# First aggregation layer: edge-code index copies and code subtraction moved from GpSimd to ScalarE, interleaved with window eviction

A Trainium2 kernel in raw Bass, reviewed for correctness before it was run.

## The reference

~~~python
import numpy as np
import jax
import jax.numpy as jnp
def _softmax(x, axis=-1):
    return jax.nn.softmax(x, axis=axis)
def _gelu(x):
    return jax.nn.gelu(x, approximate=True)
def _silu(x):
    return jax.nn.silu(x)
def _sigmoid(x):
    return jax.nn.sigmoid(x)
def _layernorm(x, axis=-1, eps=1e-05):
    m = jnp.mean(x, axis=axis, keepdims=True)
    v = jnp.var(x, axis=axis, keepdims=True)
    return (x - m) / jnp.sqrt(v + eps)
def _scatter_add(tgt, idx, src, axis=0):
    return tgt.at[idx].add(src)
def _segment_sum(src, seg, n):
    return jax.ops.segment_sum(src, seg, n)
kernel_name = 'mk_gnn_preln_d2_gnn_r8_f19c20'
def setup_inputs(seed: int=0):
    np.random.seed(seed)
    _w = jnp.asarray
    def _rec_inputs():
        import jax
        import jax.numpy as jnp
        _gk = jax.random.key(seed)
        x = -0.000202 + 1 * jax.random.normal(jax.random.fold_in(_gk, 1), (6250, 128), jnp.float32)
        _s = jax.random.randint(jax.random.fold_in(_gk, 2), (100000,), 0, 6250, jnp.int32)
        _d = jax.random.randint(jax.random.fold_in(_gk, 3), (100000,), 0, 6250, jnp.int32)
        _loop = jnp.arange(6250, dtype=jnp.int32)
        src = jnp.concatenate([_s, _d, _loop])
        dst = jnp.concatenate([_d, _s, _loop])
        _o = jnp.argsort(dst, stable=True)
        src = src[_o]
        dst = dst[_o]
        edge_attr_64 = 0.000189758 + 1.00013 * jax.random.normal(jax.random.fold_in(_gk, 12), (206250, 64), jnp.float32)
        return (x, src, dst, edge_attr_64)
    x, src, dst, edge_attr_64 = _rec_inputs()
    def _L0_gnn_setup():
        import jax, jax.numpy as jnp
        import numpy as np
        N, E, IN, HID = (6250, 200000, 128, 128)
        def _gcn(x, W, b, src, dst, norm):
            h = x @ W
            msg = h[src] * norm[:, None]
            out = jax.ops.segment_sum(msg, dst, num_segments=N)
            return out + b
        key = jax.random.key(seed)
        k0, k1, k2, k3 = jax.random.split(key, 4)
        x = jax.random.normal(k0, (N, IN), dtype=jnp.float32)
        edges = jax.random.randint(k1, (2, E), 0, N, dtype=jnp.int64)
        W1 = jax.random.normal(k2, (IN, HID), dtype=jnp.float32) * (1.0 / np.sqrt(IN))
        b1 = jnp.zeros((HID,), jnp.float32)
        W2 = jax.random.normal(k3, (HID, IN), dtype=jnp.float32) * (1.0 / np.sqrt(HID))
        b2 = jnp.zeros((IN,), jnp.float32)
        return {'x': x, 'edges': edges, 'W1': W1, 'b1': b1, 'W2': W2, 'b2': b2}
    _L0_gnn_all = _L0_gnn_setup()
    _L0_gnn_in = {k: v for k, v in _L0_gnn_all.items() if k in ('W1', 'b1', 'W2', 'b2')}
    del _L0_gnn_all
    def _L1_gnn_setup():
        import jax, jax.numpy as jnp
        import numpy as np
        N_NODES = 6250
        N_EDGES = 100000
        N_GRAPHS = 64
        NEG_SLOPE = 0.01
        def leaky_relu(x):
            return jnp.where(x >= 0, x, NEG_SLOPE * x)
        key = jax.random.key(seed)
        ks = jax.random.split(key, 10)
        x = jax.random.normal(ks[0], (N_NODES, 128), dtype=jnp.float32)
        edge_index = jax.random.randint(ks[1], (2, N_EDGES), 0, N_NODES, dtype=jnp.int64)
        edge_attr = jax.random.normal(ks[2], (N_EDGES, 64), dtype=jnp.float32)
        u = jax.random.normal(ks[3], (N_GRAPHS, 64), dtype=jnp.float32)
        batch = jnp.sort(jax.random.randint(ks[4], (N_NODES,), 0, N_GRAPHS, dtype=jnp.int64))
        s1 = 1.0 / np.sqrt(256)
        w1 = jax.random.uniform(ks[5], (256, 256), jnp.float32, -s1, s1)
        b1 = jnp.zeros((256,), jnp.float32)
        w2 = jax.random.uniform(ks[6], (256, 256), jnp.float32, -s1, s1)
        b2 = jnp.zeros((256,), jnp.float32)
        w3 = jax.random.uniform(ks[7], (256, 128), jnp.float32, -s1, s1)
        b3 = jnp.zeros((128,), jnp.float32)
        return {'x': x, 'edge_index': edge_index, 'edge_attr': edge_attr, 'u': u, 'batch': batch, 'w1': w1, 'b1': b1, 'w2': w2, 'b2': b2, 'w3': w3, 'b3': b3}
    _L1_gnn_all = _L1_gnn_setup()
    _L1_gnn_in = {k: v for k, v in _L1_gnn_all.items() if k in ('u', 'w1', 'b1', 'w2', 'b2', 'w3', 'b3')}
    del _L1_gnn_all
    return {'x': x, 'src': src, 'dst': dst, 'edge_attr_64': edge_attr_64, 'L0_gnn_W1': _L0_gnn_in['W1'], 'L0_gnn_b1': _L0_gnn_in['b1'], 'L0_gnn_W2': _L0_gnn_in['W2'], 'L0_gnn_b2': _L0_gnn_in['b2'], 'L1_gnn_u': _L1_gnn_in['u'], 'L1_gnn_w1': _L1_gnn_in['w1'], 'L1_gnn_b1': _L1_gnn_in['b1'], 'L1_gnn_w2': _L1_gnn_in['w2'], 'L1_gnn_b2': _L1_gnn_in['b2'], 'L1_gnn_w3': _L1_gnn_in['w3'], 'L1_gnn_b3': _L1_gnn_in['b3']}
def reference(x, src, dst, edge_attr_64, L0_gnn_W1, L0_gnn_b1, L0_gnn_W2, L0_gnn_b2, L1_gnn_u, L1_gnn_w1, L1_gnn_b1, L1_gnn_w2, L1_gnn_b2, L1_gnn_w3, L1_gnn_b3):
    import jax
    import jax.numpy as jnp
    def _L0_gnn_ref(x, edges, W1, b1, W2, b2):
        import jax, jax.numpy as jnp
        import numpy as np
        N, E, IN, HID = (6250, 200000, 128, 128)
        def _gcn(x, W, b, src, dst, norm):
            h = x @ W
            msg = h[src] * norm[:, None]
            out = jax.ops.segment_sum(msg, dst, num_segments=N)
            return out + b
        self_loop = jnp.arange(N, dtype=edges.dtype)
        src = jnp.concatenate([edges[0], self_loop])
        dst = jnp.concatenate([edges[1], self_loop])
        deg = jax.ops.segment_sum(jnp.ones_like(dst, dtype=x.dtype), dst, num_segments=N)
        dis = jax.lax.rsqrt(jnp.maximum(deg, 1.0))
        norm = dis[src] * dis[dst]
        h = jax.nn.relu(_gcn(x, W1, b1, src, dst, norm))
        h = jax.nn.relu(_gcn(h, W2, b2, src, dst, norm))
        return (x + h) * 0.5
    def _L1_gnn_ref(x, edge_index, edge_attr, u, batch, w1, b1, w2, b2, w3, b3):
        import jax, jax.numpy as jnp
        import numpy as np
        N_NODES = 6250
        N_EDGES = 100000
        N_GRAPHS = 64
        NEG_SLOPE = 0.01
        def leaky_relu(x):
            return jnp.where(x >= 0, x, NEG_SLOPE * x)
        col = edge_index[1]
        agg = jax.ops.segment_sum(edge_attr, col, num_segments=x.shape[0])
        h = jnp.concatenate([x, agg, u[batch]], axis=1)
        h = leaky_relu(h @ w1 + b1)
        h = leaky_relu(h @ w2 + b2)
        return h @ w3 + b3
    edge_index = jnp.stack([src, dst])
    batch0 = jnp.zeros((6250,), jnp.int32)
    h = jnp.maximum(_layernorm(x, axis=-1), 0.0)
    x = x + _L0_gnn_ref(h, edge_index, L0_gnn_W1, L0_gnn_b1, L0_gnn_W2, L0_gnn_b2)
    h = jnp.maximum(_layernorm(x, axis=-1), 0.0)
    x = x + _L1_gnn_ref(h, edge_index, edge_attr_64, L1_gnn_u, batch0, L1_gnn_w1, L1_gnn_b1, L1_gnn_w2, L1_gnn_b2, L1_gnn_w3, L1_gnn_b3)
    return x
_drawn_inputs = setup_inputs
def setup_inputs(seed=0):
    import zlib
    import numpy as np
    out = dict(_drawn_inputs(seed))
    spreads = {'L0_gnn_b1': (0.0, 0.579),
     'L0_gnn_b2': (0.0, 0.332),
     'L1_gnn_b1': (0.0, 0.652),
     'L1_gnn_b2': (0.0, 0.1),
     'L1_gnn_b3': (0.0, 0.1)}
    factors = {}
    for name, (base, spread) in spreads.items():
        noise = np.random.default_rng([zlib.crc32(name.encode()), seed]).standard_normal(out[name].shape)
        drawn = base * np.exp(spread * noise) if base else spread * noise
        out[name] = jnp.asarray(drawn.astype(out[name].dtype))
    for name, factor in factors.items():
        out[name] = (out[name] * factor).astype(out[name].dtype)
    return out
~~~

## The kernel before

This version passed the check below.

Parts that the change does not touch are left out, as marked.

~~~python
from contextlib import ExitStack
import concourse.bass as bass
from concourse import mybir
ALU = mybir.AluOpType
ACT = mybir.ActivationFunctionType
AX = mybir.AxisListType
F32 = mybir.dt.float32
F16 = mybir.dt.float16
I32 = mybir.dt.int32
I16 = mybir.dt.int16
P = 128
N, F = 6250, 128
E = 206250
HI = -(-N // P)
NP = HI * P
TAIL = N - (HI - 1) * P
PN = 2
MV = PN * HI
WP = 4
WN = WP * PN
NW = NP // WN
GW = 8
UW = 4
UP = UW * WP
GU = GW // UW
GN = GW * WN
NG = NW // GW
BG = 7
NB = NG // BG
BN = BG * GN
HG = HI // BG
BP = BN // PN
TP = BP // 2
FETCHES = 2 * NB
AC = 10
AE = P * AC
AT = -(-E // AE)
OVER = AT * AE - E
AH = AT // 2
AW = 44
AQ = 3
AU = 6
AS = 3
AK = 512 // AH
TURNS = AT // (AQ * AU)
TA, TB_, TC_, TC = 2, 3, 7, 7
RB = 4
CR = 3
GB = 5
SPLIT = [(k, min(GB, HI - k)) for k in range(0, HI, GB)]
EF = 64
HOT = AQ * AC * AW + EF - AW
EC = E // P
ET = E - P * EC
EDGES = ((P, slice(0, EC)), (ET, slice(EC, EC + 1)))
PADC = 2
EP = E + P * PADC
SB = 7
SR = 150
NSR = E // SR
FAR = 1e6
CLIP = 1000
SC1 = 4096.0
TOP = 16384.0
EPS = 1e-5
ROUNDS = -(-E // P) + 1
AROUNDS = -(-NP // AW)
assert OVER % AC == 0 and 0 < OVER < AE and TURNS * AQ * AU == AT and TC == TURNS - 2 and AU % AS == 0
def build(nc, x, src, dst, attr, W1, b1, W2, b2, u, w1, c1, w2, c2, w3, c3, out):
    with ExitStack() as top:
        def sb(name, shape, dt, ctx=top):
            return ctx.enter_context(nc.sbuf_tensor(name, shape, dt))
        def ps(name, shape, ctx):
            return ctx.enter_context(nc.psum_tensor(name, shape, F32))
        def sem(name, ctx=top):
            return ctx.enter_context(nc.semaphore(name))
        def scratch(name, shape, dt):
            return nc.dram_tensor(name, shape, dt, kind="Internal").ap()
        ql_d = scratch("ql_d", (EP, 2), F32)
        first_d = scratch("first_d", (NP,), F32)
        dis_d = scratch("dis_d", (NP,), F32)
        hT_d = scratch("hT_d", (F, NP), F32)
        h1T_d = scratch("h1T_d", (F, NP), F32)
        adj_d = scratch("adj_d", (P, HI, NP), F16)
        ident = sb("ident", [P, P], F32)
        ones = sb("ones", [1, P], F32)
        dis = sb("dis", [P, HI], F32)
        pstart = sb("pstart", [TP, FETCHES], F32)
        pcode = sb("pcode", [TP, FETCHES], F32)
        rounds_i = sb("rounds_i", [1, 2], I32)
        iota_mv = sb("iota_mv", [P, MV], F16)
        iota_lo = sb("iota_lo", [P, P], F16)
        inv = sb("inv", [P, 1], F32)
        scale2 = sb("scale2", [P, 1], F32)
        inv2 = sb("inv2", [P, 1], F32)
        W1_sb = sb("W1_sb", [P, F], F32)
        agg = sb("agg", [EF, NP + AW], F32)
        b1_sb = sb("b1_sb", [P, 1], F32)
        class Chain:
            def __init__(self, eng, s):
                self.eng, self.s, self.n = eng, s, 0
            def step(self, ins):
                self.n += 1
                ins.then_inc(self.s, 1)
            def wait(self):
                self.eng.wait_ge(self.s, self.n)
            def link(self, ins):
                self.step(ins)
                self.wait()
            def reuse(self, k, depth):
                if k >= depth:
                    self.eng.wait_ge(self.s, self.n - depth + 1)
        start_1 = sb("start1", [TP, FETCHES], F32)
        start_i1 = sb("start_i1", [TP, 2, 2], I32)
        ql_1 = sb("ql1", [TP, 2, 2, P, 2], F32)
        s_start1 = sem("s_start1")
        indices1 = sem("indices1")
        fetched1 = [sem(f"fetched1_{h}") for h in range(2)]
        relative1 = sem("relative1")
        adj_ready = [sem(f"adj_ready{h}") for h in range(2)]
        s_gate = sem("s_gate")
        def gate(eng, s, value):
            eng.wait_ge(s, value)
            eng.sem_inc(s_gate, 1)
        def inverse_root(ch, y, root, d, t):
            ch.link(nc.vector.reciprocal(y, root))
            ch.link(nc.vector.tensor_tensor(t, y, y, ALU.mult))
            ch.link(nc.vector.tensor_tensor(t, t, d, ALU.mult))
            ch.link(nc.vector.tensor_scalar(t, t, -0.5, 1.5, ALU.mult, ALU.add))
            ch.link(nc.vector.tensor_tensor(y, y, t, ALU.mult))
        def fetch_codes(pool, start, start_i, ql, indices, fetched, r, i, h):
            nc.gpsimd.tensor_copy(start_i[:, h, :], start[:, bass.ds(i * 4 + 2 * h, 2)]).then_inc(indices, 1)
            gate(pool, indices, r * NB + i * 2 + (h + 1))
            for k in range(2):
                nc.gpsimd.indirect_dma_start(
                    out=ql[:, h, k, :, :].rearrange("p s t -> p (s t)"), out_offset=None, in_=ql_d,
                    in_offset=bass.IndirectOffsetOnAxis(ap=start_i[:, h, k:k + 1], axis=0)).then_inc(fetched[h], 16)
        def subtract_codes(pool, ql, fetched, relative, r, i, h):
            gate(pool, fetched[h], r * (NB // 2 * 32) + i * 32 + 32)
            nc.gpsimd.tensor_tensor(
                ql[:, h, :, :, 0], ql[:, h, :, :, 0],
                pcode[:, bass.ds(i * 4 + 2 * h, 2)].unsqueeze(2).to_broadcast([TP, 2, P]), ALU.subtract
            ).then_inc(relative, 1)
            gate(pool, relative, (r * NB + i * 2 + h) * 2 + 1)
            nc.gpsimd.tensor_scalar(ql[:, h, :, :, 0], ql[:, h, :, :, 0], float(CLIP), None, ALU.min
                                    ).then_inc(relative, 1)
        TB = 4
        NT = 4
        CW = NT * P
        BATCH = [(k, min(TB, HI - k)) for k in range(0, HI, TB)]
        def load_nodes(sp, tile, s):
            sp.dma_start(tile[:, 0:HI - 1, :], x[0:(HI - 1) * P, :].rearrange("(c p) f -> p c f", p=P)).then_inc(s, 16)
            sp.dma_start(tile[0:TAIL, HI - 1, :], x[(HI - 1) * P:N, :]).then_inc(s, 16)
        with ExitStack() as pre:
            adst = sb("adst", [AH, 2, AE], I32, pre)
            heads_i = sb("heads_i", [1, NSR], I32, pre)
            heads = sb("heads", [1, NSR], F32, pre)
        with ExitStack() as pre:
            src_i = sb("src_i", [P, EC + 1], I32, pre)
            dst_i = sb("dst_i", [P, EC + 1], I32, pre)
            hi_i = sb("hi_i", [P, EC + 1], I32, pre)
            ql = sb("ql", [P, EC + 1, 2], F32, pre)
        g_hi = sb("g_hi", [P, HI, F], F16)
        g_lo = sb("g_lo", [P, HI, F], F16)
# ... lines 165 to 168 left out
        with ExitStack() as ph:
# ... lines 170 to 278 left out
            AFILL = [(t, c, min(AK, AC - c)) for t in range(2) for c in range(0, AC, AK)]
# ... lines 280 to 286 left out
            def _(sp):
# ... lines 288 to 300 left out
                def load_unit(r, i, k):
                    n = (r * TURNS + i) * AU + k
                    if k == 0:
                        at = sp.value_load(at_i[0:1, bass.ds(i, 1)], min_val=0, max_val=E - AE)
                    gate(sp, s_summed, n + 1)
                    for q, m in ((0, 1), (1, AQ - 1)) if k == 0 else ((0, AQ),):
                        first = at if k == 0 and q == 0 else i * (AU * AQ * AE) + ((k * AQ + q) * AE - OVER)
                        sp.dma_start(arows[:, k, q:q + m, :, :].rearrange("p q c f -> p q (c f)"),
                                     attr[bass.ds(first, m * AE), :].rearrange("(q p c) f -> p q (c f)", q=m, p=P)
                                     ).then_inc(s_loaded[k], 16)
                with sp.Fori(0, TURNS - 1) as i:
                    for k in range(AU):
                        load_unit(0, i, k)
                rounds = attr_rounds(sp)
                with sp.Fori(0, rounds) as r:
                    start = first_turn(sp, r)
                    with sp.Fori(start, TURNS) as i:
                        for k in range(AU):
                            load_unit(r, i, k)
# ... lines 320 to 323 left out
            def _(pool):
                nc.gpsimd.iota(rel[:, :], [[1, P]], base=0, channel_multiplier=-1,
                               allow_small_or_imprecise_dtypes=True).then_inc(s_iota, 1)
                nc.gpsimd.memset(ones[:, :], 1.0).then_inc(s_iota, 1)
                nc.gpsimd.iota(tgt[:, :], [[P, HI]], base=0, channel_multiplier=1,
                               allow_small_or_imprecise_dtypes=True).then_inc(s_targets, 1)
                nc.gpsimd.memset(hot[:, :, :], 0.0).then_inc(s_const, 1)
                nc.gpsimd.iota(at_i[:, :], [[AU * AQ * AE, TURNS]], base=-OVER, channel_multiplier=0,
                               allow_small_or_imprecise_dtypes=True).then_inc(s_const, 1)
                nc.gpsimd.iota(iota_w[:, :], [[1, AW]], base=0, channel_multiplier=0,
                               allow_small_or_imprecise_dtypes=True).then_inc(s_const, 1)
                nc.gpsimd.iota(cap[:, :], [[AW, AROUNDS]], base=0, channel_multiplier=0,
                               allow_small_or_imprecise_dtypes=True).then_inc(s_const, 1)
                nc.gpsimd.memset(agg[:, :], 0.0).then_inc(s_const, 1)
                pool.wait_ge(s_const, 5)
                nc.gpsimd.memset(at_i[:, 0:1], 0).then_inc(s_const, 1)
                nc.gpsimd.memset(from_i[:, 1:AROUNDS], 0).then_inc(s_const, 1)
                nc.gpsimd.memset(from_i[:, 0:1], TURNS - 1).then_inc(s_const, 1)
                nc.gpsimd.memset(cnt[:, HI:HI + 1], float(E)).then_inc(s_targets, 1)
                nc.gpsimd.memset(half[:, :], NSR / 2.0 - 1.0).then_inc(s_targets, 1)
                nc.gpsimd.memset(qlpad[:, 0:PADC * 2:2], FAR).then_inc(s_pads, 1)
                nc.gpsimd.memset(qlpad[:, 1:PADC * 2:2], 0.0).then_inc(s_pads, 1)
                nc.gpsimd.iota(iota_mv[:, :], [[1, HI], [HI, PN]], base=0, channel_multiplier=0,
                               allow_small_or_imprecise_dtypes=True)
                nc.gpsimd.iota(iota_lo[:, :], [[1, P]], base=0, channel_multiplier=0,
                               allow_small_or_imprecise_dtypes=True)
                nc.gpsimd.iota(pcode[:, :], [[MV * TP, FETCHES]], base=0, channel_multiplier=MV,
                               allow_small_or_imprecise_dtypes=True)
                for k in range(HI):
                    if k % SB == 0:
                        pool.wait_ge(s_rows_i, k // SB + 1)
                    if k % SB == 0 and k >= RB * SB:
                        pool.wait_ge(s_recounted, k - (RB - 1) * SB)
                    nc.gpsimd.indirect_dma_start(
                        out=rows[:, k % (RB * SB), :], out_offset=None, in_=dst.rearrange("(r c) -> r c", c=SR),
                        in_offset=bass.IndirectOffsetOnAxis(ap=row_i[:, k:k + 1], axis=0)).then_inc(s_rows[k // SB], 16)
                pool.wait_ge(s_dis, 1)
                nc.gpsimd.tensor_scalar(sdis[:, :], dis[:, :], SC1, 0.0, ALU.mult, ALU.add).then_inc(s_sdis, 1)
                pool.wait_ge(s_firstT, 1)
                pool.dma_start(first_d.rearrange("(p c) -> p c", p=HI), firstT[:, :]).then_inc(s_first_d, 16)
                pool.wait_ge(s_first_d, 16)
                pool.dma_start(startT[:, :], first_d.rearrange("(k p) -> k p", k=FETCHES)).then_inc(s_startT, 16)
                pool.wait_ge(s_disT, 1)
                pool.dma_start(dis_d.rearrange("(p c) -> p c", p=HI), disT[:, :]).then_inc(s_first_d, 16)
                for q, (k, n) in enumerate(SPLIT):
                    pool.wait_ge(s_hi, q + 1)
                    nc.gpsimd.tensor_tensor(g_lo[:, k:k + n, :], scaled[:, q % 2, 0:n, :], g_hi[:, k:k + n, :],
                                            ALU.subtract).then_inc(s_lo, 1)
                pool.wait_ge(s_bound, 3)
                nc.gpsimd.partition_all_reduce(bound[:, :], bound[:, :], P, bass.bass_isa.ReduceOp.max
                                               ).then_inc(s_bound, 1)
                pool.wait_ge(s_pstart, 1)
# ... lines 376 to 382 left out
            def _(dve):
                ch = Chain(dve, s_dve)
                def make_hot(r, i, k):
                    n = (r * TURNS + i) * AU + k
                    dve.wait_ge(s_summed, n + 4)
                    nc.vector.tensor_tensor(
                        hot[:, k % AS, 0:AQ * AC * AW].rearrange("p (e n) -> p e n", n=AW),
                        iota_w[:, :].unsqueeze(1).to_broadcast([P, AQ * AC, AW]),
                        relT[:, bass.ds((i * AU + k) * AQ, AQ), :].rearrange("p q c -> p (q c)")
                        .unsqueeze(2).to_broadcast([P, AQ * AC, AW]), ALU.is_equal).then_inc(s_hot, 1)
                def add_unit(r, i, k):
                    n = (r * TURNS + i) * AU + k
                    at = [dve.value_load(base_i[0:1, bass.ds((i * AU + k) * AQ + q, 1)], min_val=0, max_val=NP)
                          for q in range(AQ)]
                    dve.wait_ge(s_summed, n + (AU + 1))
                    for q in range(AQ):
                        dve.wait_ge(s_moved, n * AQ + (q + AS * AQ))
                        nc.vector.tensor_tensor(agg[:, bass.ds(at[q], AW)], agg[:, bass.ds(at[q], AW)],
                                                agg_p[0:EF, k % AS, q * EF:q * EF + AW], ALU.add).then_inc(s_moved, 1)
                def unit(i, k):
# ... lines 403 to 539 left out
            def _(act):
# ... lines 541 to 594 left out
                def keep(i):
                    k, n = BATCH[i]
                    act.wait_ge(s_turned, i + 1)
                    if i >= 2:
                        act.wait_ge(s_hT[i % 2], 16 * (i // 2))
                    nc.scalar.copy(hT[:, i % 2, 0:n * P], tp[:, i % 2, 0:n * P]).then_inc(s_kept, 1)
                    act.wait_ge(s_kept, i + 1)
                    act.dma_start(hT_d[:, k * P:(k + n) * P], hT[:, i % 2, 0:n * P]).then_inc(s_hT[i % 2], 16)
                for i, (k, n) in enumerate(BATCH):
# ... lines 604 to 612 left out
                    if i == 2:
                        act.wait_ge(s_pads, 2)
                        act.wait_ge(s_codes, 2)
                        act.dma_start(ql_d[0:P * EC, :].rearrange("(p c) t -> p (c t)", p=P),
                                      ql[:, 0:EC, :].rearrange("p c t -> p (c t)")).then_inc(s_stored, 16)
                        with nc.allow_non_contiguous_dma(reason="the last edges, one per partition"):
                            act.dma_start(ql_d[P * EC:E, :].rearrange("(p c) t -> p (c t)", c=1),
                                          ql[0:ET, EC, :]).then_inc(s_stored, 16)
                        act.dma_start(ql_d[E:EP, :].rearrange("(p c) t -> p (c t)", p=P), qlpad[:, :]
                                      ).then_inc(s_stored, 16)
                keep(len(BATCH) - 1)
                def scale(q):
# ... lines 625 to 631 left out
                    act.wait_ge(s_scaled, q + 1)
                    nc.scalar.copy(g_hi[:, k:k + n, :], scaled[:, q % 2, 0:n, :]).then_inc(s_hi, 1)
                act.wait_ge(s_norm_p, 1)
                nc.scalar.activation(norm[:, :], norm_p[:, :], ACT.Sqrt).then_inc(s_norm, 1)
# ... lines 636 to 723 left out
        def aggregate(layer, total):
            with ExitStack() as ph:
                start, start_i, ql = start_1, start_i1, ql_1
                code = sb(f"code{layer}", [P, 2, 2, BP, 2], F16, ph)
                st = sb(f"st{layer}", [P, 2, GU, UP, P], F16, ph)
                adj = adj_all[:, 0:2 * HI * BN].rearrange("p (b h n) -> p b h n", b=2, h=HI)
                mv = adj_all[:, 2 * HI * BN:2 * HI * BN + 2 * GU * UP * MV].rearrange(
                    "p (b u w n) -> p b u w n", b=2, u=GU, w=UP)
                win_p = ps(f"win_p{layer}", [P, 4, 512], ph)
                dense_p = ps(f"dense_p{layer}", [P, 2, 512], ph)
                code_p = ps(f"code_p{layer}", [P, 2, 2, TP], ph)
                if layer == 1:
                    s_start, indices, fetched, relative = s_start1, indices1, fetched1, relative1
                else:
                    s_start, indices, relative = (sem(f"{n}{layer}", ph) for n in ("s_start", "indices", "relative"))
                    fetched = [sem(f"fetched{layer}_{h}", ph) for h in range(2)]
                turned = sem(f"turned{layer}", ph)
                codes_ready = sem(f"codes_ready{layer}", ph)
                hot_ready = sem(f"hot_ready{layer}", ph)
                built = sem(f"built{layer}", ph)
                evicted = sem(f"evicted{layer}", ph)
                saved = sem(f"saved{layer}", ph)
                dense_done = sem(f"dense_done{layer}", ph)
                taken = sem(f"taken{layer}", ph)
                zeroed = sem(f"zeroed{layer}", ph)
                block = ph.enter_context(nc.Block())
                def either(eng, build):
                    rounds = load_rounds(eng)
                    if layer == 1:
                        build(eng, rounds)
                    else:
                        with eng.If(rounds > 1):
                            for h in range(2):
                                eng.wait_ge(adj_ready[h], 16)
                            build(eng, rounds)
                        with eng.Else():
                            eng.sem_inc(s_gate, 1)
                @block.gpsimd
                def _(pool):
                    def fetch(r, i, h):
                        gate(pool, turned, r * NB + i * 2 + (h + 1))
                        fetch_codes(pool, start, start_i, ql, indices, fetched, r, i, h)
                    def subtract(r, i, h):
                        subtract_codes(pool, ql, fetched, relative, r, i, h)
                    def next_round(r):
                        nc.gpsimd.tensor_scalar(start[:, :], start[:, :], float(P), float(E), ALU.add, ALU.min
                                                ).then_inc(s_start, 1)
                        gate(pool, s_start, r + 2)
                    def build_first(pool, rounds):
                        nc.gpsimd.memset(total[:, :], 0.0).then_inc(zeroed, 1)
                        with pool.Fori(0, rounds) as r:
                            with pool.Fori(0, NB // 2 - 1) as i:
                                for h in range(2):
                                    fetch(r, i + 1, h)
                                    subtract(r, i + 1, h)
                            next_round(r)
                            for h in range(2):
                                fetch(r + 1, 0, h)
                                subtract(r + 1, 0, h)
                    def build(pool, rounds):
                        nc.gpsimd.memset(total[:, :], 0.0).then_inc(zeroed, 1)
                        nc.gpsimd.tensor_copy(start[:, :], pstart[:, :]).then_inc(s_start, 1)
                        gate(pool, s_start, 1)
                        with pool.Fori(0, rounds) as r:
                            fetch(r, 0, 0)
                            with pool.Fori(0, NB // 2 - 1) as i:
                                fetch(r, i, 1)
                                subtract(r, i, 0)
                                fetch(r, i + 1, 0)
                                subtract(r, i, 1)
                            fetch(r, NB // 2 - 1, 1)
                            for h in range(2):
                                subtract(r, NB // 2 - 1, h)
                            next_round(r)
                    either(pool, build_first if layer == 1 else build)
                @block.vector
                def _(dve):
                    def group(r, b, j):
                        n = r * NW + b * (BG * GW) + j * GW
                        gate(dve, codes_ready, r * NB + b + 2)
                        for u in range(GU):
                            pairs = bass.ds(j * (GU * UP) + u * UP, UP)
                            dve.wait_ge(built, n + (u + 1) * UW)
                            for hot, iota, t, width in ((st, iota_lo, 1, P), (mv, iota_mv, 0, MV)):
                                ins = nc.vector.tensor_tensor(
                                    hot[:, bass.ds((b * BG + j) % 2, 1), u, :, :]
                                    .rearrange("p a w (n t) -> p (a w) n t", t=2),
                                    iota[:, :].rearrange("p (n t) -> p n t", t=2).unsqueeze(1)
                                    .to_broadcast([P, UP, width // 2, 2]),
                                    code[:, bass.ds(b % 2, 1), t, pairs, :].rearrange("p a w t -> p (a w) t")
                                    .unsqueeze(2).to_broadcast([P, UP, width // 2, 2]), ALU.is_equal)
                            ins.then_inc(hot_ready, 1)
                    def add_block(r, b):
                        dve.wait_ge(dense_done, r * NB + b + 2)
                        nc.vector.tensor_tensor(
                            total[:, bass.ds(b * BN, BN)], total[:, bass.ds(b * BN, BN)],
                            dense_p[:, bass.ds(b % 2, 1), 0:BN].rearrange("p b n -> p (b n)"), ALU.add
                        ).then_inc(taken, 1)
                    def build(dve, rounds):
                        dve.sem_inc(taken, 2)
                        with dve.Fori(0, rounds) as r:
                            with dve.Fori(0, 2) as b:
                                with dve.Fori(0, BG) as j:
                                    group(r, b, j)
                            dve.wait_ge(zeroed, 1)
                            with dve.Fori(2, NB) as b:
                                with dve.Fori(0, 2) as j:
                                    group(r, b, j)
                                add_block(r, b - 2)
                                with dve.Fori(2, BG) as j:
                                    group(r, b, j)
                            add_block(r, NB - 2)
                            add_block(r, NB - 1)
                    either(dve, build)
                @block.scalar
                def _(act):
                    def take_codes(r, b):
                        gate(act, turned, r * NB + b + 3)
                        gate(act, hot_ready, (r * NB + b) * (BG * GU) + 1)
                        nc.scalar.copy(
                            code[:, bass.ds(b % 2, 1), :, :, :].rearrange("p a t w d -> p (a t w) d"),
                            code_p[:, :, :, :].rearrange("p t k w -> p (t k w)").unsqueeze(2)
                            .to_broadcast([P, 2 * BP, 2])).then_inc(codes_ready, 1)
                    def evict_block(r, b):
                        with act.Fori(0, BG) as j:
                            for k in range(GW):
                                gate(act, built, r * NW + b * (BG * GW) + j * GW + (2 * GW + k + 1))
                                nc.scalar.copy(
                                    adj[:, bass.ds(b % 2, 1), :, bass.ds(j * GN + k * WN, WN)]
                                    .rearrange("p b h d -> p (b h) d"),
                                    win_p[:, k % 4, 0:WP * MV].rearrange("p (h d) -> p h d", d=WN)
                                ).then_inc(evicted, 1)
                        if layer == 1:
                            gate(act, saved, (r * NB + b) * 16 + 16)
                            gate(act, evicted, r * NW + b * (BG * GW) + (BG * GW + 4))
                            act.dma_start(adj_d[:, :, bass.ds(b * BN, BN)],
                                          adj[:, bass.ds(b % 2, 1), :, :].rearrange("p b h n -> p (b h) n")
                                          ).then_inc(saved, 16)
                    def build(act, rounds):
                        act.sem_inc(evicted, 4)
                        act.sem_inc(saved, 16)
                        act.sem_inc(hot_ready, 2 * BG * GU)
                        act.sem_inc(codes_ready, 1)
                        with act.Fori(0, rounds) as r:
                            take_codes(r, 0)
                            with act.Fori(0, NB - 1) as b:
                                take_codes(r, b + 1)
                                evict_block(r, b)
                            evict_block(r, NB - 1)
                        if layer == 1:
                            gate(act, saved, rounds * (NB * 16) + 16)
                    either(act, build)
                @block.tensor
                def _(pe):
                    def turn_codes(r, b, h):
                        gate(pe, relative, r * (2 * NB) + b * 2 + 2)
                        gate(pe, codes_ready, r * NB + b + 1)
                        for k in range(2):
                            for t in range(2):
                                ins = nc.tensor.transpose(code_p[:, t, k, :],
                                                            ql[:, h, k, :, t], ident[0:TP, 0:TP])
                        ins.then_inc(turned, 1)
                    def build_window(r, i, odd, k):
                        n = r * NW + i * GW + (k + 1)
                        if k % UW == 0:
                            pe.wait_ge(hot_ready, (r * NG + i) * GU + (k // UW + 1 + 2 * BG * GU))
                        pe.wait_ge(evicted, n)
                        for c in range(WP):
                            pair = k % UW * WP + c
                            ins = nc.tensor.matmul(win_p[:, k % 4, 0:WP * MV]
                                                   .rearrange("p (h c t) -> p h c t", c=WP, t=PN)[:, :, c, :],
                                                   st[:, odd, k // UW, pair, :], mv[:, odd, k // UW, pair, :],
                                                   start=True, stop=True)
                        ins.then_inc(built, 1)
                    def open_block(r, b):
                        gate(pe, evicted, r * NW + b * (BG * GW) + (BG * GW + 4))
                        gate(pe, taken, r * NB + b + 1)
                    def multiply(half, j, k):
                        c = j * HG + k
                        for g in (g_hi, g_lo):
                            ins = nc.tensor.matmul(dense_p[:, half, 0:BN], g[:, c, :], adj[:, half, c, :],
                                                   start=(c == 0 and g is g_hi), stop=(c == HI - 1 and g is g_lo))
                        if c == HI - 1:
                            ins.then_inc(dense_done, 1)
                    def build(pe, rounds):
                        pe.sem_inc(built, 2 * GW)
                        pe.sem_inc(turned, 2)
                        pe.sem_inc(dense_done, 1)
                        def build_and_multiply(r, b, half):
                            for j in range(BG):
                                for k in range(GW):
                                    build_window(r, b * BG + j, (1 - half + j) % 2, k)
                                    if j == 0 and k == GW - HG:
                                        open_block(r, b - 1)
                                    if k >= GW - HG:
                                        multiply(half, j, k - (GW - HG))
                        with pe.Fori(0, rounds) as r:
                            turn_codes(r, 0, 0)
# ... lines 922 to 935 left out
        def first_layer_end(total):
            with ExitStack() as ph:
# ... lines 938 to 981 left out
                def _(dve):
# ... lines 983 to 1001 left out
                    LATE = 3
# ... lines 1003 to 1008 left out
                def _(act):
                    def high(i):
# ... lines 1011 to 1015 left out
                        ins.then_inc(s_hi, 1)
                    act.dma_start(adj_in[:, 0, :, 0:P], adj_d[:, :, (HI - 1) * P:HI * P]).then_inc(adj_ready[0], 16)
                    for i, (k, n) in enumerate(BATCH):
                        if i == 4:
                            act.dma_start(adj_in[:, 1, :, :], adj_d[:, :, 0:CW]).then_inc(adj_ready[1], 16)
                        act.wait_ge(s_lin, i + 1)
                        nc.scalar.activation(hn[:, k * P:(k + n) * P], lin_p[:, i % 2, 0:n * P], ACT.Relu,
                                             bias=b1_sb[:, 0:1]).then_inc(s_hn, 1)
                        if i >= 1:
                            high(i - 1)
                    high(len(BATCH) - 1)
                @block.tensor
                def _(pe):
# ... lines 1029 to 1037 left out
                    for i, (k, n) in enumerate(BATCH):
# ... lines 1039 to 1041 left out
                        nc.tensor.matmul(lin_p[:, i % 2, 0:n * P], W1_sb[:, :], total[:, k * P:(k + n) * P],
                                         start=True, stop=True).then_inc(s_lin, 1)
                        if i >= 1:
                            turn(i - 1)
                    turn(len(BATCH) - 1)
        def second_layer_and_mlp():
            M1, M2 = w1.shape[1] // P, w2.shape[1] // P
            assert M1 == M2
            KU = F + EF
            SLOPE = 0.01
            NC = HI // NT
            SMALL = 4
            AFTER = (5, 9, 26, 29, 36, 43, 46)
            assert HI == NC * NT + 1 and NC % 2 == 0
            with ExitStack() as ph:
# ... lines 1057 to 1124 left out
                CHAIN = 16 + 3 * NT
# ... lines 1126 to 1136 left out
                def _(sp):
# ... lines 1138 to 1150 left out
                    def program(sp, one_round):
                        def load(i, h, n):
# ... lines 1153 to 1155 left out
                            if one_round and two_before(i):
                                gate(sp, dense_done, c + 1)
                                sp.dma_start(adj_in[:, h, :, 0:w], adj_d[:, :, cols]).then_inc(adj_ready[h], 16)
                            if two_before(i):
                                gate(sp, y_added, c + 1)
# ... lines 1161 to 1199 left out
                def _(dve):
# ... lines 1201 to 1206 left out
                    def program(dve, one_round):
                        def finish(i, h, n):
# ... lines 1209 to 1211 left out
                            def link(ins):
                                step[0] += 1
                                ins.then_inc(s_chain, 1)
                                dve.wait_ge(s_chain, c * CHAIN + step[0])
                            dve.wait_ge(small_ready[h], (i + 1) * (16 * (SMALL if one_round else SMALL + 1)))
                            link(nc.vector.tensor_tensor(cur[:, h, 0:w], cur[:, h, 0:w], disb[:, h, 0:w], ALU.mult))
                            if one_round:
# ... lines 1219 to 1272 left out
                def _(act):
                    act.wait_ge(s_w, 16 * 11)
                    act.wait_ge(s_c1, 1)
                    def program(act, one_round):
                        def take(i, h, n):
                            c = i * 2 + h
                            gate(act, dense_done, c + 3)
                            act.wait_ge(mixed, c + 1)
                            nc.scalar.copy(tot[:, h, 0:n * P], dense_p[:, h, 0:n * P]).then_inc(tot_ready, 1)
                        def finish(i, h, n):
                            c = i * 2 + h
# ... lines 1284 to 1294 left out
                            for z, bias, zp_done, z_ready in ((z1, c1_sb, z1p_done, z1_ready),
                                                              (z2, c2_sb, z2p_done, z2_ready)):
                                for q in range(M1):
                                    gate(act, zp_done, c * M1 + (q + 1))
                                    nc.scalar.activation(z[:, q, 0:w], zz_p[:, q, 0:w], ACT.Identity,
                                                         bias=bias[:, q:q + 1]).then_inc(z_ready, 1)
                            gate(act, yT_done, c + 1)
                            nc.scalar.activation(yT[:, 0:w], yT_p[:, 0:w], ACT.Identity, bias=c3_sb[:, 0:1]
# ... lines 1303 to 1315 left out
                def _(pe):
# ... lines 1317 to 1324 left out
                    def stages(i, h, n):
# ... lines 1326 to 1345 left out
                        def mlp1():
                            pe.wait_ge(hT_ready, c + 1)
                            for q in range(M1):
                                nc.tensor.matmul(zz_p[:, q, 0:w], w1a[:, q * P:(q + 1) * P], hT[:, 0:w],
                                                 start=False, stop=True).then_inc(z1p_done, 1)
                        def mlp2():
                            for k in range(M1):
# ... lines 1353 to 1426 left out
_INS = ['x', 'src', 'dst', 'edge_attr_64', 'L0_gnn_W1', 'L0_gnn_b1', 'L0_gnn_W2', 'L0_gnn_b2', 'L1_gnn_u',
        'L1_gnn_w1', 'L1_gnn_b1', 'L1_gnn_w2', 'L1_gnn_b2', 'L1_gnn_w3', 'L1_gnn_b3']
def kernel(**inputs):
# ... lines 1430 to 1435 left out
    for name in _INS:
        a = _np.ascontiguousarray(inputs[name])
        arrays[f"in_{name}_dram"] = a
        args.append(nc.dram_tensor(f"in_{name}_dram", a.shape, _mybir.dt.from_np(a.dtype), kind="ExternalInput").ap())
    out = nc.dram_tensor("out_0_dram", (6250, 128), _mybir.dt.float32, kind="ExternalOutput").ap()
# ... lines 1441 to 1444 left out
~~~

## The change

The change relieves GpSimd in the first layer's fetch loop, leaving it only the indirect gathers for blocks 2 to 13. ScalarE converts the next start indices to int32 and makes the gathered codes relative with an Identity activation whose bias is the new table `negcode`. Except for the index conversions of blocks 2 and 3, which come at the start of a round, each of these steps sits after the third of a block's seven eviction groups, so a gather runs while windows are built and evicted. The first pair of blocks of every round, and the whole second-layer path, stay as they were.

~~~diff
--- before.py
+++ after.py
@@ -86,8 +86,9 @@
         ones = sb("ones", [1, P], F32)
         dis = sb("dis", [P, HI], F32)
         pstart = sb("pstart", [TP, FETCHES], F32)
         pcode = sb("pcode", [TP, FETCHES], F32)
+        negcode = sb("negcode", [TP, FETCHES], F32)
         rounds_i = sb("rounds_i", [1, 2], I32)
         iota_mv = sb("iota_mv", [P, MV], F16)
         iota_lo = sb("iota_lo", [P, P], F16)
         inv = sb("inv", [P, 1], F32)
@@ -129,8 +130,10 @@
             ch.link(nc.vector.tensor_scalar(t, t, -0.5, 1.5, ALU.mult, ALU.add))
             ch.link(nc.vector.tensor_tensor(y, y, t, ALU.mult))
         def fetch_codes(pool, start, start_i, ql, indices, fetched, r, i, h):
             nc.gpsimd.tensor_copy(start_i[:, h, :], start[:, bass.ds(i * 4 + 2 * h, 2)]).then_inc(indices, 1)
+            gather_codes(pool, start_i, ql, indices, fetched, r, i, h)
+        def gather_codes(pool, start_i, ql, indices, fetched, r, i, h):
             gate(pool, indices, r * NB + i * 2 + (h + 1))
             for k in range(2):
                 nc.gpsimd.indirect_dma_start(
                     out=ql[:, h, k, :, :].rearrange("p s t -> p (s t)"), out_offset=None, in_=ql_d,
@@ -347,8 +350,10 @@
                                allow_small_or_imprecise_dtypes=True)
                 nc.gpsimd.iota(iota_lo[:, :], [[1, P]], base=0, channel_multiplier=0,
                                allow_small_or_imprecise_dtypes=True)
                 nc.gpsimd.iota(pcode[:, :], [[MV * TP, FETCHES]], base=0, channel_multiplier=MV,
+                               allow_small_or_imprecise_dtypes=True)
+                nc.gpsimd.iota(negcode[:, :], [[-MV * TP, FETCHES]], base=0, channel_multiplier=-MV,
                                allow_small_or_imprecise_dtypes=True)
                 for k in range(HI):
                     if k % SB == 0:
                         pool.wait_ge(s_rows_i, k // SB + 1)
@@ -773,10 +778,10 @@
                         nc.gpsimd.memset(total[:, :], 0.0).then_inc(zeroed, 1)
                         with pool.Fori(0, rounds) as r:
                             with pool.Fori(0, NB // 2 - 1) as i:
                                 for h in range(2):
-                                    fetch(r, i + 1, h)
-                                    subtract(r, i + 1, h)
+                                    gate(pool, turned, r * NB + (i * 2 + 2) + (h + 1))
+                                    gather_codes(pool, start_i, ql, indices, fetched, r, i + 1, h)
                             next_round(r)
                             for h in range(2):
                                 fetch(r + 1, 0, h)
                                 subtract(r + 1, 0, h)
@@ -843,33 +848,68 @@
                         nc.scalar.copy(
                             code[:, bass.ds(b % 2, 1), :, :, :].rearrange("p a t w d -> p (a t w) d"),
                             code_p[:, :, :, :].rearrange("p t k w -> p (t k w)").unsqueeze(2)
                             .to_broadcast([P, 2 * BP, 2])).then_inc(codes_ready, 1)
-                    def evict_block(r, b):
-                        with act.Fori(0, BG) as j:
+                    def evict_groups(r, b, first, last):
+                        with act.Fori(first, last) as j:
                             for k in range(GW):
                                 gate(act, built, r * NW + b * (BG * GW) + j * GW + (2 * GW + k + 1))
                                 nc.scalar.copy(
                                     adj[:, bass.ds(b % 2, 1), :, bass.ds(j * GN + k * WN, WN)]
                                     .rearrange("p b h d -> p (b h) d"),
                                     win_p[:, k % 4, 0:WP * MV].rearrange("p (h d) -> p h d", d=WN)
                                 ).then_inc(evicted, 1)
+                    def save(r, b):
+                        gate(act, saved, (r * NB + b) * 16 + 16)
+                        gate(act, evicted, r * NW + b * (BG * GW) + (BG * GW + 4))
+                        act.dma_start(adj_d[:, :, bass.ds(b * BN, BN)],
+                                      adj[:, bass.ds(b % 2, 1), :, :].rearrange("p b h n -> p (b h) n")
+                                      ).then_inc(saved, 16)
+                    def evict_block(r, b):
+                        evict_groups(r, b, 0, BG)
                         if layer == 1:
-                            gate(act, saved, (r * NB + b) * 16 + 16)
-                            gate(act, evicted, r * NW + b * (BG * GW) + (BG * GW + 4))
-                            act.dma_start(adj_d[:, :, bass.ds(b * BN, BN)],
-                                          adj[:, bass.ds(b % 2, 1), :, :].rearrange("p b h n -> p (b h) n")
-                                          ).then_inc(saved, 16)
+                            save(r, b)
+                    def next_indices(r, i, h):
+                        gate(act, fetched[h], r * (NB // 2 * 32) + i * 32)
+                        nc.scalar.copy(start_i[:, h, :], start[:, bass.ds(i * 4 + 2 * h, 2)]).then_inc(indices, 1)
+                    def subtract(r, i, h):
+                        gate(act, fetched[h], r * (NB // 2 * 32) + i * 32 + 32)
+                        for k in range(2):
+                            nc.scalar.activation(ql[:, h, k, :, 0], ql[:, h, k, :, 0], ACT.Identity,
+                                                 bias=negcode[:, bass.ds(i * 4 + (2 * h + k), 1)]).then_inc(relative, 1)
+                    def pair(r, i, more):
+                        for h in range(2):
+                            b = i * 2 + h
+                            take_codes(r, b + 1)
+                            evict_groups(r, b, 0, 3)
+                            subtract(r, i + 1, h)
+                            if more:
+                                next_indices(r, i + 2, h)
+                            evict_groups(r, b, 3, BG)
+                            save(r, b)
                     def build(act, rounds):
                         act.sem_inc(evicted, 4)
                         act.sem_inc(saved, 16)
                         act.sem_inc(hot_ready, 2 * BG * GU)
                         act.sem_inc(codes_ready, 1)
                         with act.Fori(0, rounds) as r:
-                            take_codes(r, 0)
-                            with act.Fori(0, NB - 1) as b:
-                                take_codes(r, b + 1)
-                                evict_block(r, b)
+                            if layer == 1:
+                                gate(act, s_start, r + 1)
+                                for h in range(2):
+                                    gate(act, fetched[h], r * (NB // 2 * 32) + 32)
+                                for h in range(2):
+                                    next_indices(r, 1, h)
+                                take_codes(r, 0)
+                                with act.Fori(0, NB // 2 - 2) as i:
+                                    pair(r, i, True)
+                                pair(r, NB // 2 - 2, False)
+                                take_codes(r, NB - 1)
+                                evict_block(r, NB - 2)
+                            else:
+                                take_codes(r, 0)
+                                with act.Fori(0, NB - 1) as b:
+                                    take_codes(r, b + 1)
+                                    evict_block(r, b)
                             evict_block(r, NB - 1)
                         if layer == 1:
                             gate(act, saved, rounds * (NB * 16) + 16)
                     either(act, build)
~~~

## The check

The check is the build for the chip, then a run in the instruction-level simulator with its race detector on. The run must end, and the outputs must be finite and agree with the reference within bounds. The ways it can end:

A. it passes
B. a data race: two accesses to the same memory (SBUF, PSUM or DRAM) that nothing orders, a PSUM bank conflict among them
C. a semaphore race: a wait that different increments can meet, or an increment or clear that is not ordered with a wait and can change what the wait sees
D. deadlock or hang: instructions wait on each other for ever, whether the build finds the cycle, the simulator stops, or the run times out
E. NaN or inf turns up in an output or on the way
F. wrong values: finite, but they differ from the reference by more than the check allows
G. a read of memory that was never written or still holds another tile's data, or an access out of bounds
H. the build refuses the kernel: no space, an operand or instruction that the hardware rules do not allow, or a check of the builder such as low-precision accumulation
I. the chip stops the program with an error

## The review, before the run

**Numerics of the codes (least trusted).** The old path ran `subtract_codes`, an add followed by `ALU.min` with `CLIP` = 1000. The new ScalarE `subtract` only adds `negcode`, so blocks 2 to 13 lose the clamp.

For ordinary windows this is harmless. 128 sorted edges, at about 66 per pair, span a few pairs, so relative codes stay in the hundreds.

The end of the edge list differs. Rows E to EP of `ql_d` hold `FAR` = 1e6. Nodes 6250 to 6271 have no edges, so pairs 3125 to 3135 should start at E and fetch only pads. Their `pcode` runs from 306250 to 307230, so the difference is about 693000. The last real pairs also read some pads.

That value is finite in fp32 `ql` and in `code_p`. `take_codes(r, 13)` then copies it into `code`, which is F16 with a maximum of 65504, so it becomes inf. The later `is_equal` would give 0 and the sums would stay right, but an inf is written on the way. The clamp existed to prevent this. All pairs from 3125 on lie in block 13, and block 13 is always processed, even with one round.

**`relative`.** Each block still gets two increments, now one per activation, and PE waits for `r * (2 * NB) + b * 2 + 2`. Blocks 2 to 12 are clean.

Block 13 is doubtful. After block 12 is turned, Pool runs `fetch(r + 1, 0, 0)` and its first subtract, raising the count from 26 to 27. ScalarE must first evict 24 windows before its two increments for block 13. By the count alone, PE's wait for 28 could be met by one Pool and one ScalarE increment.

The data still look ordered. The visible waits imply that block 13 is turned after block 11's windows are built, although PE's outer loop is not shown. Those windows wait on `evicted` counts that ScalarE issues after `subtract(r, 6, 1)`. A strict semaphore check could still object. Pool's own wait for 29 needs both ScalarE increments and gets them, so it does not hang.

**`indices` and `start_i`.** The prologue should leave 2, ScalarE adds 3 to 14, and Pool adds 15 and 16 after its own wait for 14. In the next round ScalarE waits on both `fetched[h]` before adding, so the two engines' increments are ordered. `next_indices` overwrites `start_i[:, h]` only after the gather that read it has landed (`r * (NB // 2 * 32) + i * 32`).

**`start`.** ScalarE waits `s_start >= r + 1`. Pool's `next_round` follows the wait for index 14, after ScalarE's last read. Safe.

**`ql`.** The gather waits `turned` at `r * NB + (i * 2 + 2) + (h + 1)`, the same value as `fetch(r, i + 1, h)`. The activation waits for 32 more on `fetched[h]`. Safe.

**Trips and progress.** `pair` runs for i = 0 to 5: takes 1 to 12, evictions 0 to 11, subtracts for blocks 2 to 13. Then come take 13 and evictions 12 and 13. Every block is handled once. Subtract of block 2 needs turn 0 and index 3, both available, so there is no wait cycle.

**`adj`, `saved`, `evicted`.** Groups 0 to 2 and 3 to 6 keep the order, and `save` keeps its waits. Unchanged.

**`negcode`.** It is built by iota beside `pcode`, in an earlier block like `iota_lo`, so it is written before use. Values to 307230 are exact in fp32. It costs 112 bytes per partition.

**Operands.** The ScalarE skill page gives ACTIVATE as `func(scale * in + bias)` with a per-partition pointer bias, which fits. The bias has a loop-dependent column, a form not seen elsewhere here, so a small build risk remains. Start indices up to 206250 convert exactly to int32.

Chances: A 0.23, B 0.04, C 0.20, D 0.02, E 0.44, F 0.02, G 0.01, H 0.03, I 0.01.

Forecast: E

## The result

The version produced NaN or inf.

~~~text
NonfiniteError: code1 has 143472 nonfinite elements, 71.484375%
~~~

## The repair

A later version passed the same check. Against the failing version:

~~~diff
--- before.py
+++ after.py
@@ -81,19 +81,18 @@
         dis_d = scratch("dis_d", (NP,), F32)
         hT_d = scratch("hT_d", (F, NP), F32)
         h1T_d = scratch("h1T_d", (F, NP), F32)
         adj_d = scratch("adj_d", (P, HI, NP), F16)
         ident = sb("ident", [P, P], F32)
         ones = sb("ones", [1, P], F32)
         dis = sb("dis", [P, HI], F32)
         pstart = sb("pstart", [TP, FETCHES], F32)
         pcode = sb("pcode", [TP, FETCHES], F32)
-        negcode = sb("negcode", [TP, FETCHES], F32)
         rounds_i = sb("rounds_i", [1, 2], I32)
         iota_mv = sb("iota_mv", [P, MV], F16)
         iota_lo = sb("iota_lo", [P, P], F16)
         inv = sb("inv", [P, 1], F32)
         scale2 = sb("scale2", [P, 1], F32)
         inv2 = sb("inv2", [P, 1], F32)
         W1_sb = sb("W1_sb", [P, F], F32)
         agg = sb("agg", [EF, NP + AW], F32)
         b1_sb = sb("b1_sb", [P, 1], F32)
@@ -135,23 +134,23 @@
         def gather_codes(pool, start_i, ql, indices, fetched, r, i, h):
             gate(pool, indices, r * NB + i * 2 + (h + 1))
             for k in range(2):
                 nc.gpsimd.indirect_dma_start(
                     out=ql[:, h, k, :, :].rearrange("p s t -> p (s t)"), out_offset=None, in_=ql_d,
                     in_offset=bass.IndirectOffsetOnAxis(ap=start_i[:, h, k:k + 1], axis=0)).then_inc(fetched[h], 16)
         def subtract_codes(pool, ql, fetched, relative, r, i, h):
             gate(pool, fetched[h], r * (NB // 2 * 32) + i * 32 + 32)
             nc.gpsimd.tensor_tensor(
-                ql[:, h, :, :, 0], ql[:, h, :, :, 0],
-                pcode[:, bass.ds(i * 4 + 2 * h, 2)].unsqueeze(2).to_broadcast([TP, 2, P]), ALU.subtract
+                ql[:, h, :, :, 0], pcode[:, bass.ds(i * 4 + 2 * h, 2)].unsqueeze(2).to_broadcast([TP, 2, P]),
+                ql[:, h, :, :, 0], ALU.subtract
             ).then_inc(relative, 1)
             gate(pool, relative, (r * NB + i * 2 + h) * 2 + 1)
-            nc.gpsimd.tensor_scalar(ql[:, h, :, :, 0], ql[:, h, :, :, 0], float(CLIP), None, ALU.min
+            nc.gpsimd.tensor_scalar(ql[:, h, :, :, 0], ql[:, h, :, :, 0], 0.0, None, ALU.max
                                     ).then_inc(relative, 1)
         TB = 4
         NT = 4
         CW = NT * P
         BATCH = [(k, min(TB, HI - k)) for k in range(0, HI, TB)]
         def load_nodes(sp, tile, s):
             sp.dma_start(tile[:, 0:HI - 1, :], x[0:(HI - 1) * P, :].rearrange("(c p) f -> p c f", p=P)).then_inc(s, 16)
             sp.dma_start(tile[0:TAIL, HI - 1, :], x[(HI - 1) * P:N, :]).then_inc(s, 16)
         with ExitStack() as pre:
@@ -340,25 +339,23 @@
                 nc.gpsimd.memset(agg[:, :], 0.0).then_inc(s_const, 1)
                 pool.wait_ge(s_const, 5)
                 nc.gpsimd.memset(at_i[:, 0:1], 0).then_inc(s_const, 1)
                 nc.gpsimd.memset(from_i[:, 1:AROUNDS], 0).then_inc(s_const, 1)
                 nc.gpsimd.memset(from_i[:, 0:1], TURNS - 1).then_inc(s_const, 1)
                 nc.gpsimd.memset(cnt[:, HI:HI + 1], float(E)).then_inc(s_targets, 1)
                 nc.gpsimd.memset(half[:, :], NSR / 2.0 - 1.0).then_inc(s_targets, 1)
                 nc.gpsimd.memset(qlpad[:, 0:PADC * 2:2], FAR).then_inc(s_pads, 1)
                 nc.gpsimd.memset(qlpad[:, 1:PADC * 2:2], 0.0).then_inc(s_pads, 1)
-                nc.gpsimd.iota(iota_mv[:, :], [[1, HI], [HI, PN]], base=0, channel_multiplier=0,
+                nc.gpsimd.iota(iota_mv[:, :], [[-1, HI], [-HI, PN]], base=CLIP, channel_multiplier=0,
                                allow_small_or_imprecise_dtypes=True)
                 nc.gpsimd.iota(iota_lo[:, :], [[1, P]], base=0, channel_multiplier=0,
                                allow_small_or_imprecise_dtypes=True)
-                nc.gpsimd.iota(pcode[:, :], [[MV * TP, FETCHES]], base=0, channel_multiplier=MV,
-                               allow_small_or_imprecise_dtypes=True)
-                nc.gpsimd.iota(negcode[:, :], [[-MV * TP, FETCHES]], base=0, channel_multiplier=-MV,
+                nc.gpsimd.iota(pcode[:, :], [[MV * TP, FETCHES]], base=CLIP, channel_multiplier=MV,
                                allow_small_or_imprecise_dtypes=True)
                 for k in range(HI):
                     if k % SB == 0:
                         pool.wait_ge(s_rows_i, k // SB + 1)
                     if k % SB == 0 and k >= RB * SB:
                         pool.wait_ge(s_recounted, k - (RB - 1) * SB)
                     nc.gpsimd.indirect_dma_start(
                         out=rows[:, k % (RB * SB), :], out_offset=None, in_=dst.rearrange("(r c) -> r c", c=SR),
                         in_offset=bass.IndirectOffsetOnAxis(ap=row_i[:, k:k + 1], axis=0)).then_inc(s_rows[k // SB], 16)
@@ -868,20 +865,20 @@
                         evict_groups(r, b, 0, BG)
                         if layer == 1:
                             save(r, b)
                     def next_indices(r, i, h):
                         gate(act, fetched[h], r * (NB // 2 * 32) + i * 32)
                         nc.scalar.copy(start_i[:, h, :], start[:, bass.ds(i * 4 + 2 * h, 2)]).then_inc(indices, 1)
                     def subtract(r, i, h):
                         gate(act, fetched[h], r * (NB // 2 * 32) + i * 32 + 32)
                         for k in range(2):
-                            nc.scalar.activation(ql[:, h, k, :, 0], ql[:, h, k, :, 0], ACT.Identity,
-                                                 bias=negcode[:, bass.ds(i * 4 + (2 * h + k), 1)]).then_inc(relative, 1)
+                            nc.scalar.activation(ql[:, h, k, :, 0], ql[:, h, k, :, 0], ACT.Relu, scale=-1.0,
+                                                 bias=pcode[:, bass.ds(i * 4 + (2 * h + k), 1)]).then_inc(relative, 1)
                     def pair(r, i, more):
                         for h in range(2):
                             b = i * 2 + h
                             take_codes(r, b + 1)
                             evict_groups(r, b, 0, 3)
                             subtract(r, i + 1, h)
                             if more:
                                 next_indices(r, i + 2, h)
                             evict_groups(r, b, 3, BG)
~~~

## Which parts matter

Each of these was run through the same check:

- the repair without its part at lines 90 to 90 (from `negcode = sb("negcode", [TP, FETCHES], F32)`) of the failing version: passed the check
- only the part of the repair at lines 353 to 355 (from `nc.gpsimd.iota(pcode[:, :], [[MV * TP, FETCHES]], base=0, channel_mult`) of the failing version: read memory that it had not written, or went out of bounds ("RuntimeError: Attempt to read data for sbuf tensor negcode (id: 11) accessed memory that's uninitialized")
- only the part of the repair at lines 877 to 878 (from `nc.scalar.activation(ql[:, h, k, :, 0], ql[:, h, k, :, 0], ACT.Identit`) of the failing version: gave wrong values ("output 0 (6250, 128): relative error 2.108e-01 (under 2e-2 is asked for); farthest at (4132, 55): 1.0176252126693726 for -1.5797868967056274")
- the repair without its part at lines 144 to 148 (from `ql[:, h, :, :, 0], ql[:, h, :, :, 0],`) of the failing version: gave wrong values ("output 0 (6250, 128): relative error 4.056e-02 (under 2e-2 is asked for); farthest at (137, 81): 0.22207096219062805 for 0.8374547958374023")
- the repair without its part at lines 349 to 349 (from `nc.gpsimd.iota(iota_mv[:, :], [[1, HI], [HI, PN]], base=0, channel_mul`) of the failing version: gave wrong values ("output 0 (6250, 128): relative error 1.048e-01 (under 2e-2 is asked for); farthest at (5418, 81): -0.1539388746023178 for 0.49621525406837463")
- only the part of the repair at lines 144 to 148 (from `ql[:, h, :, :, 0], ql[:, h, :, :, 0],`) of the failing version: produced NaN or inf, as before

## Why

**The fault.** Before the change, every block's codes passed through `subtract_codes`. That function subtracts `pcode` and then applies `nc.gpsimd.tensor_scalar(ql[:, h, :, :, 0], ql[:, h, :, :, 0], float(CLIP), None, ALU.min`. For blocks 2 to 13 of a round, the new ScalarE `subtract` only adds `bias=negcode[:, bass.ds(i * 4 + (2 * h + k), 1)]` under `ACT.Identity`. The clamp at 1000 is gone.

**Where it bites.** Rows E to EP of `ql_d` hold `FAR` = 1e6. Block 13 covers pairs 13 × 224 = 2912 to 3135. Nodes stop at 6249, so pairs 3125 to 3135 have no edges and fetch only pads. Their base is 98 × pair, 306250 to 307230, so the relative code is 692770 to 693750. That is finite in the fp32 `ql` and `code_p`. `take_codes` then copies it into `code`, which is `F16` with a largest finite value of 65504, and it becomes inf.

**The count in the message.** 143472 / 0.71484375 = 200704 = 128 × 16 × 98. That is the shape of the `code` operand in the `mv` compare of `group`: 128 partitions, `UP` = 16 pairs, each code broadcast over `MV` = 98. So 143472 / 98 = 1464 of 2048 codes were nonfinite.

The last unit of block 13 (j = 6, u = 1) reads pairs 208 to 223 of the block, which are pairs 3120 to 3135. Eleven of them are all pads: 11 × 128 = 1408. The other 56 are pad rows reached by the last real pairs; pair 3124 alone would give 56 if it has 72 edges. The error is therefore counted on the operand that VectorE reads, which the ScalarE copy wrote.

**The repair.** It turns the code round. `pcode` starts at `base=CLIP`, and ScalarE computes `ACT.Relu, scale=-1.0` with that bias, giving max(0, 1000 − relative). One activation now subtracts and clamps, and a pad becomes 0. `iota_mv` counts down from 1000, so a relative code of 0 to 97 matches at 1000 to 903, integers that F16 holds exactly. Pool's `subtract_codes` uses the same form, because it still produces the first pair of blocks. This is a cure: the clamp is back and the outputs agree.

**What the partial runs show.**
- The activation lines alone run finite but give wrong values. With `pcode` still based at 0, Relu turns every non-negative relative code into 0.
- The `pcode` lines alone also delete the iota of `negcode`, hence the uninitialized read.
- Without the `iota_mv` line, real codes near 1000 are compared with 0 to 97, and the values are wrong.
- Without the `subtract_codes` lines, blocks 0 and 1 get relative − 1000 and match nothing. The farthest element, node 137, lies in block 0.
- Removing the `negcode` allocation is only tidying; the repair passes without it.

**Not settled.** The edge counts of the last pairs are not printed, so the split of the 56 is an inference. Whether the failing version's outputs would have been right had the run gone on is not run. The even count of `relative` increments from two engines is unchanged in the repair, which passed, so it is not the cause.

## On a chip

Probably only the checker objects: an inf, or any value far above 97, fails `ALU.is_equal` against `iota_mv` and contributes 0, which is what the old clamp to 1000 achieved. This rests on the code; nothing shown says what ScalarE writes when an fp32 value overflows fp16, and no chip run is shown.

## The review in hindsight

The review was right, on the step "a maximum of 65504, so it becomes inf", reached by following the pad value from `FAR` through the missing `ALU.min` into the F16 `code` tile. It also put the bad pairs in block 13 and noted that the last real pairs read pads, which accounts for the 56 codes beyond the 1408.

There is one small flaw. It describes the old path as "an add followed by `ALU.min`", while the code subtracts. Its remark that an inf is written on the way holds; the count in the message fits a report made on the operand of the later compare.

It kept 0.20 on a semaphore race over `relative`. The repair leaves those increments and waits as they were and passes, so the check had no objection there. The same holds for its doubt about a bias with a loop-dependent column, a form the repair still uses.

## What to carry to other kernels

When arithmetic moves to another engine, list every operation of the old sequence and find each one in the new one; a clamp that does nothing for ordinary data may exist for padding. Push the sentinel value through each later dtype, not only the one it is computed in, and look at the blocks that read padding, here the last one. If a clamp is folded in by reversing a code's sign or offset, every producer of the code and the table it is compared with must change together: leaving out the `subtract_codes` lines or the `iota_mv` line gave wrong values here.
